# A change to a kernel

A Trainium2 kernel in Tile for eight cores. Each change is traced through the code before it is run; then its result is given, and at the end why.

## The inputs

From the reference program:

~~~python
kernel_name = 'mk_seq_postln_d1_jaxref_r4_49c945'
_drawn_inputs = setup_float32
def setup_float32(seed: int=0):
    np.random.seed(seed)
    _w = jnp.asarray
    def _L0_attn_setup():
        import jax, jax.numpy as jnp
        import numpy as np
        DIM_MODEL = 512
        DQK = 64
        DV = 64
        NUM_HEADS = 32
        NUM_GROUPS = 8
        H_PER_G = NUM_HEADS // NUM_GROUPS
        ROPE_THETA = 10000.0
        RMS_EPS = 1e-06
        def _rope(x):
            d = x.shape[-1]
            s = x.shape[-2]
            inv_freq = 1.0 / ROPE_THETA ** (jnp.arange(0, d, 2, dtype=jnp.float32) / d)
            ang = jnp.arange(s, dtype=jnp.float32)[:, None] * inv_freq[None, :]
            cos, sin = (jnp.cos(ang), jnp.sin(ang))
            x1, x2 = (x[..., :d // 2], x[..., d // 2:])
            return jnp.concatenate([x1 * cos - x2 * sin, x2 * cos + x1 * sin], axis=-1)
        key = jax.random.key(0)
        k1, k2, k3 = jax.random.split(key, 3)
        b, s = (2, 512)
        concat = NUM_HEADS * DQK + NUM_GROUPS * (DQK + DV)
        x = jax.random.normal(k1, (b, s, DIM_MODEL), dtype=jnp.float32)
        w_in = jax.random.normal(k2, (concat, DIM_MODEL), dtype=jnp.float32) * DIM_MODEL ** (-0.5)
        w_out = jax.random.normal(k3, (DIM_MODEL, NUM_HEADS * DV), dtype=jnp.float32) * (NUM_HEADS * DV) ** (-0.5)
        rms_w = jnp.ones((DIM_MODEL,), dtype=jnp.float32)
        return {'x': x, 'w_in': w_in, 'w_out': w_out, 'rms_w': rms_w}
    _L0_attn_in = _L0_attn_setup()
    def _L0_ffn_setup():
        import jax, jax.numpy as jnp
        import numpy as np
        def ternary_quantize(t, threshold, scale):
            return jnp.where(t > threshold, scale, jnp.where(t < -threshold, -scale, 0.0)).astype(t.dtype)
        key = jax.random.key(0)
        k1, k2, k3 = jax.random.split(key, 3)
        B, S, D = (4, 1024, 512)
        x = jax.random.normal(k1, (B, S, D), dtype=jnp.float32)
        weight = jax.random.normal(k2, (D, D), dtype=jnp.float32) * 0.02
        rram_variation = jax.random.normal(k3, (D, D), dtype=jnp.float32) * 0.05
        return {'x': x, 'weight': weight, 'rram_variation': rram_variation}
    _L0_ffn_in = _L0_ffn_setup()
    _d = {'L0_attn_x': _L0_attn_in['x'], 'L0_attn_w_in': _L0_attn_in['w_in'], 'L0_attn_w_out': _L0_attn_in['w_out'], 'L0_attn_rms_w': _L0_attn_in['rms_w'], 'L0_ffn_weight': _L0_ffn_in['weight'], 'L0_ffn_rram_variation': _L0_ffn_in['rram_variation']}
    _x0 = _d['L0_attn_x']
    _d['L0_attn_x'] = jax.random.normal(jax.random.fold_in(jax.random.key(0), 1), (2, 1024, 512), dtype=_x0.dtype)
    del _x0
    return _d
def setup_float32(seed=0):
    import zlib
    import numpy as np
    out = dict(_drawn_inputs(seed))
    spreads = {'L0_attn_rms_w': (1.0, 0.2)}
    factors = {}
    for name, (base, spread) in spreads.items():
        noise = np.random.default_rng([zlib.crc32(name.encode()), seed]).standard_normal(out[name].shape)
        drawn = base * np.exp(spread * noise) if base else spread * noise
        out[name] = jnp.asarray(drawn.astype(out[name].dtype))
    for name, factor in factors.items():
        out[name] = (out[name] * factor).astype(out[name].dtype)
    return out
def setup_inputs():
    return {k: jnp.asarray(v).astype(jnp.bfloat16) for k, v in setup_float32(0).items()}
~~~

## The kernel

This version passes the check below.

~~~python
import numpy as np
import ml_dtypes
from concourse import mybir, bass
from concourse.libnrt import (PhysicalAddress, get_dma_mask_from_physical, logical_to_physical_core_id)
ET = mybir.EngineType
SAFE = float((8 * 64) ** 2)
AF = mybir.ActivationFunctionType
OP = mybir.AluOpType
BF = mybir.dt.bfloat16
F32 = mybir.dt.float32
bf16 = ml_dtypes.bfloat16
def input_shard_spec():
    return {
        "L0_attn_x": ("core_a", None, None),
        "L0_attn_w_out": (None, ("core_b", "hbm")),
    }
def _peer(arm, r):
    lg = arm.logical - arm.logical % 8 + r
    ph = logical_to_physical_core_id(lg, arm.node_id_4, trn_type="TRN2")
    pa = PhysicalAddress.from_phys(ph, node_id=arm.node_id_4)
    return pa, get_dma_mask_from_physical(int(arm) % 128, ph)
def _pick(mask, lo, n):
    e = [k for k in range(16) if mask >> k & 1]
    return sum(1 << k for k in e[lo:lo + n])
def _tables():
    d, s = 64, 1024
    inv = 1.0 / 10000.0 ** (np.arange(0, d, 2, dtype=np.float32) / d)
    ang = np.arange(s, dtype=np.float32)[:, None] * inv[None, :].astype(np.float32)
    cos, sin = np.cos(ang).T, np.sin(ang).T
    c = np.concatenate([cos] * 4, 0)
    sn = np.concatenate([-sin, sin, -sin, sin], 0)
    ident = np.eye(128, dtype=np.float32)
    rot = np.zeros((128, 128), np.float32)
    for m in range(128):
        rot[m ^ 32, m] = 1.0
    half = (np.arange(128)[:, None] // 64 == np.arange(128)[None, :] // 64).astype(np.float32)
    pair = 0.5 * (np.arange(128)[:, None] % 64 == np.arange(128)[None, :] % 64)
    return c.astype(bf16), sn.astype(bf16), np.concatenate([ident, rot, 2 * ident, half], 1).astype(bf16), pair.astype(np.float32)
def kernel(tc, ins, outs):
    nc = tc.nc
    x, w_in, w_out = ins["L0_attn_x"], ins["L0_attn_w_in"], ins["L0_attn_w_out"]
    rms_w, fw, fv = ins["L0_attn_rms_w"], ins["L0_ffn_weight"], ins["L0_ffn_rram_variation"]
    out = outs[0]
    tcos, tsin, tmat, tpair = _tables()
    dcos = nc.inline_tensor(tcos, name="tcos")
    dsin = nc.inline_tensor(tsin, name="tsin")
    dmat = nc.inline_tensor(tmat, name="tmat")
    dpair = nc.inline_tensor(tpair, name="tpair")
    def mm(o, l, r, start, stop):
        nc.tensor.matmul(o, lhsT=l, rhs=r, start=start, stop=stop, skip_group_check=True)
    with (
        tc.tile_pool(name="const", bufs=1) as cp,
        tc.tile_pool(name="work", bufs=2) as wp,
        tc.tile_pool(name="psS", bufs=2, space=bass.MemoryType.PSUM) as psS,
        tc.tile_pool(name="psO", bufs=2, space=bass.MemoryType.PSUM) as psO,
        tc.tile_pool(name="psM", bufs=2, space=bass.MemoryType.PSUM) as psM,
        tc.manual_schedule(engines={ET.PE, ET.Activation, ET.SP, ET.Pool}),
    ):
        xT = cp.tile([128, 4, 1024], BF, name="xT")
        wraw = cp.tile([128, 4, 768], BF, name="wraw")
        rw = cp.tile([128, 4], BF, name="rw")
        mats = cp.tile([128, 512], BF, name="mats")
        ident, rotm, ident2, half = (mats[:, i * 128:(i + 1) * 128] for i in range(4))
        cosT = cp.tile([128, 1024], BF, name="cosT")
        sinT = cp.tile([128, 1024], BF, name="sinT")
        x0 = cp.tile([128, 2, 512], BF, name="x0")
        nc.scalar.dma_start(out=mats[:], in_=dmat[:, :])
        nc.scalar.dma_start(out=x0[:], in_=x[0, 0:256, :].rearrange("(j p) m -> p j m", p=128))
        sq4 = nc.sync.partition_id() % 4
        nc.sync.dma_start_transpose(out=wraw[:, :, 512:640], in_=w_in[bass.ds(sq4 * 128 + 2048, 128), :])
        nc.sync.dma_start_transpose(out=wraw[:, :, 0:512], in_=w_in[bass.ds(sq4 * 512, 512), :])
        nc.sync.dma_start_transpose(out=wraw[:, :, 640:768], in_=w_in[bass.ds(sq4 * 128 + 2560, 128), :])
        nc.scalar.dma_start(out=rw[:], in_=rms_w[:].rearrange("(k p) -> p k", p=128))
        nc.scalar.dma_start(out=cosT[:, 0:256], in_=dcos[:, 0:256])
        nc.scalar.dma_start(out=sinT[:, 0:256], in_=dsin[:, 0:256])
        nc.scalar.preload_act_table_set("natural_log_exp_and_others")
        for b in range(1, 4):
            nc.sync.dma_start_transpose(out=xT[:, :, b * 256:(b + 1) * 256], in_=x[0, b * 256:(b + 1) * 256, :])
        nc.sync.dma_start(out=cosT[:, 256:1024], in_=dcos[:, 256:1024])
        nc.sync.dma_start(out=sinT[:, 256:1024], in_=dsin[:, 256:1024])
        woT = cp.tile([128, 4, 512], BF, name="woT")
        fT = cp.tile([128, 4, 512], BF, name="fT")
        vT = cp.tile([128, 4, 512], BF, name="vT")
        nc.sync.dma_start_transpose(out=woT[:], in_=w_out[:, :])
        nc.sync.dma_start_transpose(out=fT[:], in_=fw[:, :])
        nc.sync.dma_start_transpose(out=vT[:], in_=fv[:, :])
        pair = cp.tile([128, 128], F32, name="pair")
        nc.sync.dma_start(out=pair[:], in_=dpair[:, :])
        xres = [cp.tile([128, 512 if e == 0 else 256], BF, name=f"xres{e}") for e in range(3)]
        nc.sync.dma_start(out=xres[0][:], in_=x[0, bass.ds(sq4 * 128, 128), :])
        for e in (1, 2):
            for o in range(2):
                nc.sync.dma_start(out=xres[e][64 * o:64 * o + 64, :],
                                  in_=x[0, bass.ds(sq4 * 64 + 256 + 256 * e, 64), o * 256:(o + 1) * 256])
        eps5 = cp.tile([128, 1], F32, name="eps5")
        eps6 = cp.tile([128, 1], F32, name="eps6")
        nc.vector.memset(eps5[:], 1e-5)
        nc.vector.memset(eps6[:], 1e-6)
        ln33 = cp.tile([128, 1], F32, name="ln33")
        nc.vector.memset(ln33[:], float(np.log(0.33)))
        ones = cp.tile([128, 128], BF, name="ones")
        nc.vector.memset(ones[:], 1.0)
        zeros = cp.tile([128, 512], BF, name="zeros")
        nc.vector.memset(zeros[:], 0.0)
        v1 = cp.tile([128, 8, 2, 65], BF, name="v1")
        nc.vector.memset(v1[:, :, :, 64:65], 1.0)
        rcv = [cp.tile([128, 4, 512 if e == 0 else 256], BF, name=f"rcv{e}") for e in range(3)]
        g = [cp.tile([128, 8 if e == 0 else 4, 512], BF, name=f"g{e}") for e in range(3)]
        pslow = cp.tile([128, 8, 512], BF, name="pslow")
        nc.gpsimd.memset(pslow[:], 0.0)
        fast = cp.tile([128, 1], F32, name="fast")
        nc.vector.memset(fast[:], 1.0)
        for e in range(3):
            nc.gpsimd.memset(g[e][:], 0.0)
        wT = cp.tile([128, 4, 768], BF, name="wT")
        qk = cp.tile([128, 5, 1024], BF, name="qk")
        ob = cp.tile([128, 8, 512], BF, name="ob")
        oT = cp.tile([128, 4, 1024], BF, name="oT")
        wfT = cp.tile([128, 4, 512], BF, name="wfT")
        def scale_w(part):
            for k in range(4):
                if part == "q":
                    o = wT[:, k, 0:512].rearrange("p (h g d) -> p g h d", h=4, g=2)
                    i = wraw[:, k, 0:512].rearrange("p (g h d) -> p g h d", h=4, g=2)
                else:
                    c = 512 if part == "k" else 640
                    o, i = wT[:, k, c:c + 128], wraw[:, k, c:c + 128]
                nc.vector.tensor_scalar(out=o, in0=i, scalar1=rw[:, k:k + 1], scalar2=None, op0=OP.mult)
        rb, cs, s4s, qss, qrs = {}, {}, {}, {}, {}
        def prep0(b):
            bs = slice(b * 256, (b + 1) * 256)
            if b == 0:
                pt = psM.tile([128, 4, 256], BF, name="ptx", tag="M")
                for j in range(2):
                    for k in range(4):
                        nc.tensor.transpose(pt[:, k, j * 128:(j + 1) * 128], x0[:, j, k * 128:(k + 1) * 128], ident)
                nc.vector.tensor_copy(out=xT[:, :, bs], in_=pt[:])
            sq = wp.tile([128, 4, 256], BF, name="sq")
            nc.scalar.activation(out=sq[:], in_=xT[:, :, bs], func=AF.Square)
            s2 = wp.tile([128, 2, 256], BF, name="s2")
            nc.vector.tensor_tensor(out=s2[:], in0=sq[:, 0:2, :], in1=sq[:, 2:4, :], op=OP.add)
            s4 = wp.tile([128, 256], BF, name="s4")
            nc.vector.tensor_tensor(out=s4[:], in0=s2[:, 0, :], in1=s2[:, 1, :], op=OP.add)
            s4s[b] = s4
        def prep1(b):
            bs = slice(b * 256, (b + 1) * 256)
            s4 = s4s.pop(b)
            ps = psM.tile([128, 258], F32, name="pss", tag="M")
            mm(ps[:, 0:256], ones[:], s4[:], True, True)
            for j in range(2):
                mm(ps[:, 256 + j:257 + j], s4[:, j * 128:(j + 1) * 128], ones[:, 0:1], True, True)
            lr = wp.tile([128, 258], F32, name="lr")
            nc.scalar.activation(out=lr[:], in_=ps[:], func=AF.Ln, scale=1.0 / 512, bias=eps6[:])
            r = cp.tile([128, 258], F32, name=f"rb{b}")
            nc.scalar.activation(out=r[:], in_=lr[:], func=AF.Exp, scale=-0.5)
            c = cp.tile([128, 2, 256], BF, name=f"cs{b}")
            eng = nc.gpsimd if b else nc.vector
            eng.tensor_tensor(out=c[:, 0, :], in0=cosT[:, bs], in1=r[:, 0:256], op=OP.mult)
            eng.tensor_tensor(out=c[:, 1, :], in0=sinT[:, bs], in1=r[:, 0:256], op=OP.mult)
            rb[b], cs[b] = r, c
        def feats(f):
            return slice(512, 640) if f == 0 else slice((f - 1) * 128, f * 128)
        def proj(b, f0, n):
            bs = slice(b * 256, (b + 1) * 256)
            ps = psM.tile([128, 512], F32, name="ps", tag="M")
            for j in range(n):
                for k in range(4):
                    mm(ps[:, j * 256:(j + 1) * 256], wT[:, k, feats(f0 + j)], xT[:, k, bs], k == 0, k == 3)
            if n == 1:
                for j in range(2):
                    for k in range(4):
                        mm(ps[:, 256 + j * 128:384 + j * 128], xT[:, k, b * 256 + j * 128:b * 256 + (j + 1) * 128],
                           wT[:, k, 640:768], k == 0, k == 3)
            if b not in qss:
                qss[b] = wp.tile([128, 5, 256], BF, name="qs")
            nc.scalar.copy(out=qss[b][:, f0:f0 + n, :], in_=ps[:, 0:n * 256].rearrange("p (j t) -> p j t", j=n))
            if n == 1:
                for j in range(2):
                    nc.vector.tensor_scalar(out=v1[:, 2 * b + j, :, 0:64],
                                            in0=ps[:, 256 + j * 128:384 + j * 128].rearrange("p (g d) -> p g d", g=2),
                                            scalar1=rb[b][:, 256 + j:257 + j], scalar2=None, op0=OP.mult)
        def rotate(b):
            qrs[b] = wp.tile([128, 5, 256], BF, name="qr")
            for i in range(4):
                nc.sync.dma_start(out=qrs[b][32 * i:32 * i + 32], in_=qss[b][32 * (i ^ 1):32 * (i ^ 1) + 32])
        def rope(b, f0, n):
            bs = slice(b * 256, (b + 1) * 256)
            qs = qss[b][:, f0:f0 + n, :]
            if b in qrs:
                pr = qrs[b][:, f0:f0 + n, :]
            else:
                pt = psM.tile([128, 512], F32, name="pr", tag="M")
                mm(pt[:, 0:n * 256], rotm, qs.rearrange("p j t -> p (j t)"), True, True)
                pr = pt[:, 0:n * 256].rearrange("p (j t) -> p j t", j=n)
            c = cs[b]
            cb = c[:, 0, :].unsqueeze(1).to_broadcast([128, n, 256])
            sb = c[:, 1, :].unsqueeze(1).to_broadcast([128, n, 256])
            t1 = wp.tile([128, 5, 256], BF, name="t1")
            nc.vector.tensor_tensor(out=t1[:, 0:n], in0=qs, in1=cb, op=OP.mult)
            t2 = wp.tile([128, 5, 256], BF, name="t2")
            nc.vector.tensor_tensor(out=t2[:, 0:n], in0=pr, in1=sb, op=OP.mult)
            nc.vector.tensor_tensor(out=qk[:, f0:f0 + n, bs], in0=t1[:, 0:n], in1=t2[:, 0:n], op=OP.add)
        def ffn_weights(a):
            t = wp.tile([128, 512], BF, name="ft")
            nc.vector.tensor_scalar(out=t[:], in0=fT[:, a, :], scalar1=0.2, scalar2=None, op0=OP.is_gt)
            u = wp.tile([128, 512], BF, name="fu")
            nc.vector.tensor_scalar(out=u[:], in0=fT[:, a, :], scalar1=-0.2, scalar2=None, op0=OP.is_lt)
            nc.vector.tensor_tensor(out=u[:], in0=u[:], in1=t[:], op=OP.subtract)
            nc.vector.tensor_scalar(out=t[:], in0=vT[:, a, :], scalar1=-1 / 0.6, scalar2=None, op0=OP.mult)
            nc.vector.tensor_tensor(out=wfT[:, a, :], in0=u[:], in1=t[:], op=OP.add)
        its = [(c, h, i) for c in range(4) for h in range(4) for i in range(c + 1)]
        P, po = {}, {}
        def qk_it(n):
            c, h, i = its[n]
            diag = i == 0
            pair = c if diag else i - 1
            s = psS.tile([128, 2, 512], F32, name="s", tag="S")
            for sub in range(2):
                kb = 2 * pair + sub
                q0 = 128 if diag and sub else 0
                for gg in range(2):
                    sl = slice(64 * gg, 64 * gg + 64)
                    mm(s[:, gg, sub * 256:sub * 256 + 256 - q0], qk[sl, 0, kb * 128:(kb + 1) * 128],
                       qk[sl, 1 + h, c * 256 + q0:(c + 1) * 256], True, True)
            m = 384 if diag else 512
            p = wp.tile([128, 2, 512], BF, name="p", bufs=5)
            nc.scalar.activation(out=p[:, :, 0:m], in_=s[:, :, 0:m], func=AF.Exp, scale=0.125)
            if diag:
                pd = p[:].rearrange("p g (s q) -> p g s q", s=2)[:, :, :, 0:128]
                nc.gpsimd.affine_select(out=pd, in_=pd, pattern=[[0, 2], [0, 2], [1, 128]], base=0,
                                        channel_multiplier=-1, compare_op=OP.is_ge, fill=0.0)
            P[n] = p
        def pv_it(n):
            c, h, i = its[n]
            diag = i == 0
            pair = c if diag else i - 1
            if diag:
                po[c, h] = psO.tile([128, 2, 2, 65], F32, name="po")
            p = P.pop(n)
            first = diag
            for sub in range(2):
                for gg in range(2):
                    for qb in range(2):
                        if diag and sub and not qb:
                            continue
                        col = sub * 256 + (0 if diag and sub else qb * 128)
                        mm(po[c, h][:, gg, qb, :], p[:, gg, col:col + 128], v1[:, 2 * pair + sub, gg, :], first, i == c)
                        first = False
            if i == c:
                o = po.pop((c, h))
                rl = wp.tile([128, 2, 2, 1], F32, name="rl")
                nc.vector.reciprocal(out=rl[:], in_=o[:, :, :, 64:65])
                nc.vector.tensor_tensor(
                    out=ob[:, 2 * c:2 * c + 2, :].rearrange("p q (g h d) -> p g q h d", g=2, h=4)[:, :, :, h, :],
                    in0=o[:, :, :, 0:64], in1=rl[:].to_broadcast([128, 2, 2, 64]), op=OP.mult)
        sqs = {}
        mxs = cp.tile([128, 2, 4], F32, name="mxs")
        def squares(b):
            bs = slice(b * 256, (b + 1) * 256)
            s2 = wp.tile([128, 5, 256], BF, name="sqk", bufs=1)
            nc.scalar.activation(out=s2[:], in_=qk[:, :, bs], func=AF.Square)
            sqs[b] = wp.tile([128, 5, 128], BF, name="am")
            nc.vector.tensor_tensor(out=sqs[b][:], in0=s2[:, :, 0:128], in1=s2[:, :, 128:256], op=OP.max)
        def extent(b):
            am = sqs.pop(b)
            mq = psM.tile([128, 512], F32, name="mq", tag="M")
            mm(mq[:], half, am[:, 1:5, :], True, True)
            nc.vector.reduce_max(out=mxs[:, 0, b:b + 1], in_=mq[:], axis=mybir.AxisListType.X)
            mk = psM.tile([128, 128], F32, name="mk", tag="M")
            mm(mk[:], half, am[:, 0, :], True, True)
            nc.vector.reduce_max(out=mxs[:, 1, b:b + 1], in_=mk[:], axis=mybir.AxisListType.X)
        def extent_max():
            m = wp.tile([128, 2, 1], F32, name="mm")
            nc.vector.reduce_max(out=m[:], in_=mxs[:], axis=mybir.AxisListType.X)
            safe = wp.tile([128, 1], BF, name="safe")
            nc.vector.tensor_scalar(out=safe[:], in0=m[:, 0, :], scalar1=m[:, 1, :], scalar2=SAFE, op0=OP.mult, op1=OP.is_le)
            go["safe"] = safe
        cnt = cp.tile([128, 1], mybir.dt.int32, name="cnt")
        def vote():
            n = psM.tile([128, 1], F32, name="n", tag="M")
            mm(n[:], ones[:], go["safe"][:], True, True)
            nc.vector.tensor_copy(out=cnt[:], in_=n[:])
        def fence():
            rv = nc.values_load(cnt[0:1, 0:1], min_val=0, max_val=128)
            with tc.If(rv < 128, preferred_fallthrough_block=False):
                mask = wraw[:].rearrange("p a b -> p (a b)")[:, 0:1920]
                nc.vector.memset(mask, 0.0)
                nc.gpsimd.affine_select(out=mask, in_=mask, pattern=[[-1, 1920]], base=896, channel_multiplier=1,
                                        compare_op=OP.is_ge, fill=-3e38)
                kz = xT[:, 0:2, :]
                nc.vector.memset(kz, 0.0)
                for gg in range(2):
                    sl = slice(64 * gg, 64 * gg + 64)
                    nc.vector.tensor_copy(out=kz[sl, gg, :], in_=qk[sl, 0, :])
                with tc.For_i(0, 8, 1) as t:
                    with tc.For_i(0, 4, 1) as h:
                        for gg in range(2):
                            s = psS.tile([128, 1024], F32, name="s", tag="S")
                            for k0 in (0, 512):
                                mm(s[:, k0:k0 + 512], qk[:, bass.ds(h + 1, 1), bass.ds(t * 128, 128)], kz[:, gg, k0:k0 + 512], True, True)
                            sc = wp.tile([128, 1024], F32, name="sc", bufs=1)
                            nc.vector.tensor_tensor(out=sc[:], in0=s[:], in1=mask[:, bass.ds(896 - t * 128, 1024)], op=OP.add)
                            mx = wp.tile([128, 1], F32, name="mx")
                            nc.vector.reduce_max(out=mx[:], in_=sc[:], axis=mybir.AxisListType.X)
                            nc.vector.tensor_scalar(out=mx[:], in0=mx[:], scalar1=-0.125, scalar2=None, op0=OP.mult)
                            pr = wp.tile([128, 1024], BF, name="ps_", bufs=1)
                            l = wp.tile([128, 1], F32, name="l")
                            nc.scalar.activation(out=pr[:], in_=sc[:], func=AF.Exp, scale=0.125, bias=mx[:], accum_out=l[:])
                            pt = psM.tile([128, 8, 128], BF, name="ptl", tag="M")
                            for k in range(8):
                                nc.tensor.transpose(pt[:, k, :], pr[:, k * 128:(k + 1) * 128], ident)
                            pT = wp.tile([128, 8, 128], BF, name="pT", bufs=1)
                            nc.vector.tensor_copy(out=pT[:], in_=pt[:])
                            o = psO.tile([128, 64], F32, name="o", tag="po")
                            for k in range(8):
                                mm(o[:], pT[:, k, :], v1[:, k, gg, 0:64], k == 0, k == 7)
                            nc.vector.reciprocal(out=l[:], in_=l[:])
                            nc.vector.tensor_scalar(out=ob[:, bass.ds(t, 1), bass.ds(h * 64 + gg * 256, 64)], in0=o[:].unsqueeze(1),
                                                    scalar1=l[:], scalar2=None, op0=OP.mult)
                for k in range(4):
                    with tc.For_i(0, 8, 1) as t:
                        pt = psM.tile([128, 128], BF, name="ptt", tag="M")
                        nc.tensor.transpose(pt[:], ob[:, bass.ds(t, 1), k * 128:(k + 1) * 128], ident)
                        nc.vector.tensor_copy(out=oT[:, k, bass.ds(t * 128, 128)], in_=pt[:])
                with tc.For_i(0, 8, 1) as t:
                    ps = psM.tile([128, 512], F32, name="pw", tag="M")
                    for k in range(4):
                        mm(ps[:], oT[:, k, bass.ds(t * 128, 128)], woT[:, k, :], k == 0, k == 3)
                    nc.vector.tensor_copy(out=pslow[:, bass.ds(t, 1), :], in_=ps[:].unsqueeze(1))
                nc.vector.tensor_copy(out=snd[0][:], in_=pslow[:, 0:4, :])
                nc.vector.memset(qk[:], 0.0)
                nc.vector.memset(fast[:], 0.0)
        def turn(c, hp, pool=psM, tag="M"):
            pt = pool.tile([128, 2, 256], BF, name="pt", tag=tag)
            for gg in range(2):
                for qb in range(2):
                    o = gg * 256 + hp * 128
                    nc.tensor.transpose(pt[:, gg, qb * 128:(qb + 1) * 128], ob[:, 2 * c + qb, o:o + 128], ident)
            nc.vector.tensor_copy(out=oT[:].rearrange("p (g hp) t -> p hp g t", g=2)[:, hp, :, c * 256:(c + 1) * 256], in_=pt[:])
        def stats(z, halves, res):
            st = wp.tile([128, 6], F32, name="st")
            nc.vector.bn_stats(out=st[:], in_=z)
            mv = wp.tile([128, 2], F32, name="mv")
            nc.vector.bn_aggr(out=mv[:], in_=st[:])
            lv = wp.tile([128, 1], F32, name="lv")
            if not halves:
                yield
                nc.scalar.activation(out=lv[:], in_=mv[:, 1:2], func=AF.Ln, bias=eps5[:])
                res.extend([mv[:, 0:1], lv])
                return
            nc.vector.scalar_tensor_tensor(out=mv[:, 1:2], in0=mv[:, 0:1], scalar=mv[:, 0:1], in1=mv[:, 1:2],
                                           op0=OP.mult, op1=OP.add)
            yield
            pm = psM.tile([128, 2], F32, name="pm", tag="M")
            mm(pm[:], pair[:], mv[:], True, True)
            m2 = wp.tile([128, 2], F32, name="m2")
            nc.vector.tensor_copy(out=m2[:], in_=pm[:])
            nv = wp.tile([128, 1], F32, name="nv")
            nc.vector.scalar_tensor_tensor(out=nv[:], in0=m2[:, 0:1], scalar=m2[:, 0:1], in1=m2[:, 1:2],
                                           op0=OP.mult, op1=OP.subtract)
            yield
            nc.scalar.activation(out=lv[:], in_=nv[:], func=AF.Ln, scale=-1.0, bias=eps5[:])
            res.extend([m2[:, 0:1], lv])
        with tc.tile_pool(name="keep", bufs=1) as kp:
          go = {}
          snd = {}
          go["F"], go["Kx"], go["Kv"] = fence, extent_max, vote
          def run(tokens):
            for t in tokens.split():
                f, arg = t[0], t[1:]
                if f == "q":
                    qk_it(int(arg))
                elif f == "p":
                    pv_it(int(arg))
                elif f in "ABC":
                    proj(int(arg), 2 * "ABC".index(f), 2 if f != "C" else 1)
                elif f in "abc":
                    rope(int(arg), 2 * "abc".index(f), 2 if f != "c" else 1)
                elif f == "x":
                    squares(int(arg))
                elif f == "y":
                    extent(int(arg))
                elif f == "R":
                    rotate(int(arg))
                elif f == "r":
                    rope(int(arg), 0, 5)
                elif f == "W":
                    pw = psM.tile([128, 512], F32, name="pw", tag="M")
                    for _ in range(int(arg)):
                        mm(pw[:], ones[:], zeros[:], True, True)
                elif f == "s":
                    prep0(int(arg))
                elif f == "S":
                    prep1(int(arg))
                elif f == "w":
                    scale_w(arg)
                elif f == "f":
                    ffn_weights(int(arg))
                elif f == "T":
                    turn(int(arg[0]), int(arg[1]))
                else:
                    go[t]()
          run("W12 s0 wk S0 wq A0 wv B0 s1 a0 C0 b0 s2 c0 S1 A1 B1 s3 q0 C1 R1 q1 S2 A2 q2 q3 p0 p1 x0 B2 r1 C2 R2 p2 p3 S3")
          run("q4 q5 A3 q6 q7 p4 p5 x1 B3 r2 q8 q9 p6 p7 y0 C3 R3 q10 q11 p8 p9 x2 y1 T00 T01 q12 q13 p10 p11 r3 y2")
          with tc.collective(replica_groups=[list(range(8))],
                             shared_outs=[t[:] for t in rcv + g], sems=6) as cc:
            def part0(e, t, ks=(0, 2, 1, 3)):
                t0 = (0, 512, 768)[e] + t * 128
                if (e, t) not in go:
                    go[e, t] = psM.tile([128, 512], F32, name="pw", tag="M")
                ps = go[e, t]
                for k in ks:
                    mm(ps[:], oT[:, k, t0:t0 + 128], woT[:, k, :], k == 0, k == 3)
            def part1(e, t, eng):
                if e not in snd:
                    snd[e] = kp.tile([128, 4 if e == 0 else 2, 512], BF, name=f"snd{e}")
                ps = go.pop((e, t))
                if e:
                    nc.vector.scalar_tensor_tensor(out=snd[e][:, t, :], in0=ps[:], scalar=fast[:], in1=pslow[:, 2 * e + 2 + t, :],
                                                   op0=OP.mult, op1=OP.add)
                else:
                    (nc.scalar.copy if eng == "a" else nc.vector.tensor_copy)(out=snd[e][:, t, :], in_=ps[:])
            def send(e):
                for arm in tc.SwitchCoreId([ET.Pool]):
                    me = arm.logical % 8
                    tr = []
                    def put(s, d, pa, mask):
                        tr.append(bass.RemoteDMATransfer(
                            srcs=[bass.Src(s)], dsts=[bass.Dst(d, rid=pa.rid, pnc=pa.pnc, write_sem=cc.sems[e].sem)],
                            dma_engine_mask=mask))
                    for i in range(4):
                        pa, m = _peer(arm, me - me % 4 + i)
                        if e == 0:
                            put(snd[e][:, i, :], rcv[e][:, me % 4, :], pa, _pick(m, 4 * i, 4))
                        else:
                            for o in range(2):
                                put(snd[e][64 * (i % 2):64 * (i % 2) + 64, i // 2, o * 256:(o + 1) * 256],
                                    rcv[e][64 * o:64 * o + 64, me % 4, :], pa, _pick(m, 4 * i + 2 * o, 2))
                    cc.remote_dma_fused(tr)
                cc.wait_inc(cc.sems[e], 16, acquire=[rcv[e][:]], expected_ns=3500)
            def tail(e):
                halves = e > 0
                w = 256 if halves else 512
                z = psM.tile([128, 512], F32, name="z", tag="M")[:, 0:w]
                mm(z, ident2, xres[e][:], True, False)
                for i in range(4):
                    mm(z, ident, rcv[e][:, i, :], False, i == 3)
                if e < 2:
                    zs = wp.tile([128, 512], F32, name="zs")[:, 0:w]
                    nc.scalar.copy(out=zs, in_=z)
                    z = zs
                yield
                res = []
                yield from stats(z, halves, res)
                mean, lv = res
                th = wp.tile([128, 1], F32, name="th")
                nc.scalar.activation(out=th[:], in_=lv[:], func=AF.Exp, scale=0.5, bias=ln33[:])
                rs = wp.tile([128, 1], F32, name="rs")
                nc.scalar.activation(out=rs[:], in_=lv[:], func=AF.Exp, scale=-0.5)
                yield
                lo = wp.tile([128, 1], F32, name="lo")
                nc.vector.tensor_tensor(out=lo[:], in0=mean, in1=th[:], op=OP.subtract)
                a = wp.tile([128, 512], BF, name="a")[:, 0:w]
                nc.vector.tensor_scalar(out=a, in0=z, scalar1=mean, scalar2=th[:], op0=OP.subtract, op1=OP.is_gt)
                nq = wp.tile([128, 512], BF, name="nq")[:, 0:w]
                nc.vector.scalar_tensor_tensor(out=nq, in0=z, scalar=lo[:], in1=a, op0=OP.is_lt, op1=OP.subtract)
                x1 = wp.tile([128, 512], F32, name="x1")[:, 0:w]
                nc.vector.tensor_scalar(out=x1, in0=z, scalar1=mean, scalar2=rs[:], op0=OP.subtract, op1=OP.mult)
                yield
                pt = psM.tile([128, 4, 128], BF, name="pt2", tag="M")
                for k in range(w // 128):
                    nc.tensor.transpose(pt[:, k, :], nq[:, k * 128:(k + 1) * 128], ident)
                nqT = wp.tile([128, 4, 128], BF, name="nqT")
                nc.vector.tensor_copy(out=nqT[:, 0:w // 128, :], in_=pt[:, 0:w // 128, :])
                yield
                hp = psM.tile([128, 512], F32, name="hp", tag="M")[:, 0:w]
                for k in range(4):
                    if halves:
                        for o in range(2):
                            mm(hp[64 * o:64 * o + 64], nqT[:, k % 2, 64 * (k // 2):64 * (k // 2) + 64],
                               wfT[:, k, o * 256:(o + 1) * 256], k == 0, k == 3)
                    else:
                        mm(hp, nqT[:, k, :], wfT[:, k, :], k == 0, k == 3)
                z2 = wp.tile([128, 512], F32, name="z2")[:, 0:w]
                nc.vector.scalar_tensor_tensor(out=z2, in0=hp, scalar=0.3, in1=x1, op0=OP.mult, op1=OP.add)
                res = []
                yield from stats(z2, halves, res)
                mean, lv = res
                rs = wp.tile([128, 1], F32, name="rs2")
                nc.scalar.activation(out=rs[:], in_=lv[:], func=AF.Exp, scale=-0.5)
                yield
                o_ = kp.tile([128, w], BF, name=f"o{e}")
                nc.vector.tensor_scalar(out=o_[:], in0=z2, scalar1=mean, scalar2=rs[:], op0=OP.subtract, op1=OP.mult)
                yield
                for arm in tc.SwitchCoreId([ET.Pool]):
                    me = arm.logical % 8
                    pa, m = _peer(arm, 0)
                    q = me % 4
                    tr = []
                    for o in range(2):
                        if halves:
                            s = o_[64 * o:64 * o + 64, :]
                            d = g[e][64 * (q % 2):64 * (q % 2) + 64, 2 * (me // 4) + q // 2, o * 256:(o + 1) * 256]
                        else:
                            s, d = o_[:, o * 256:(o + 1) * 256], g[e][:, me, o * 256:(o + 1) * 256]
                        tr.append(bass.RemoteDMATransfer(
                            srcs=[bass.Src(s)], dsts=[bass.Dst(d, rid=pa.rid, pnc=pa.pnc, write_sem=cc.sems[3 + e].sem)],
                            dma_engine_mask=_pick(m, 4 * o, 4)))
                    cc.remote_dma_fused(tr)
                    if me == 0:
                        cc.wait_inc(cc.sems[3 + e], 64, acquire=[g[e][:]], expected_ns=3500)
                r0, n = ((0, 4), (512, 2), (768, 2))[e]
                for b in range(2):
                    nc.sync.dma_start(out=out[b, r0:r0 + n * 128, :].rearrange("(j p) m -> p j m", p=128),
                                      in_=g[e][:, n * b:n * b + n, :])
            for e in range(3):
                it = tail(e)
                go[f"t{e}"] = lambda it=it: next(it, None)
                go[f"X{e}"] = lambda e=e: send(e)
                for t in range(4):
                    go[f"m{e}{t}"] = lambda e=e, t=t: part0(e, t)
                    go[f"e{e}{t}a"] = lambda e=e, t=t: part1(e, t, "a")
                    go[f"e{e}{t}v"] = lambda e=e, t=t: part1(e, t, "v")
            go["g2"] = lambda: [part0(2, t, (0, 2)) for t in range(2)]
            go["G2"] = lambda: [part0(2, t, (1, 3)) for t in range(2)]
            go["U3"] = lambda: turn(3, 1, psS, "S")
            run("q14 q15 p12 p13 T10 T11 f0 x3 q16 q17 p14 p15 m00 e00a f1 y3 Kx q18 q19 p16 p17 m01 e01v f2 Kv q20 q21 p18 p19 m02 e02a f3 "
                "q22 q23 p20 p21 p22 p23 m03 e03v F X0 q24 q25 T20 T21")
            run("q26 q27 p24 p25 m10 e10v m11 e11v X1 q28 q29 p26 p27 t0 t0 q30 q31 p28 p29 t0 t0 q32 q33 t1 p30 p31 t0 t0 t1 q34 q35 t1 p32 p33 t0 t0 t1 t0 "
                "q36 q37 t0 t1 p34 p35 t0 t1 t0 T30 q38 q39 t0 t1 p36 p37 t1 t1 t1 p38 t1 p39 t1 g2 t1 t1 t1 t1 U3 t1 t1 t1 G2 e20v e21v X2 " + "t0 t1 " * 6 + "t2 " * 20)
~~~

## The check

Each version is built for the chip and then run in the instruction-level simulator with its race detector on. The run must end, and the outputs must be finite and agree with the reference within bounds. A version can fail by a data race, a semaphore race, a deadlock, NaN or inf, wrong values, a read of memory that it has not written, or a refusal by the build. The simulator fills memory that was never written with NaN and refuses most reads of bytes that still belong to an earlier tile. Tile gives a tile its slot at its first write; tiles of one tag take their slots in the order in which the code first writes them, while other ready work may be reordered; a deadlock over slots is found when the kernel is built.

## Change 1, to the kernel above

~~~diff
--- before.py
+++ after.py
@@ -3,7 +3,7 @@
 from concourse import mybir, bass
 from concourse.libnrt import (PhysicalAddress, get_dma_mask_from_physical, logical_to_physical_core_id)
 ET = mybir.EngineType
-SAFE = float((8 * 64) ** 2)
+SAFE = 1e18
 AF = mybir.ActivationFunctionType
 OP = mybir.AluOpType
 BF = mybir.dt.bfloat16
@@ -106,49 +106,51 @@
         nc.vector.memset(v1[:, :, :, 64:65], 1.0)
         rcv = [cp.tile([128, 4, 512 if e == 0 else 256], BF, name=f"rcv{e}") for e in range(3)]
         g = [cp.tile([128, 8 if e == 0 else 4, 512], BF, name=f"g{e}") for e in range(3)]
-        pslow = cp.tile([128, 8, 512], BF, name="pslow")
-        nc.gpsimd.memset(pslow[:], 0.0)
-        fast = cp.tile([128, 1], F32, name="fast")
-        nc.vector.memset(fast[:], 1.0)
         for e in range(3):
             nc.gpsimd.memset(g[e][:], 0.0)
-        wT = cp.tile([128, 4, 768], BF, name="wT")
+        wT = cp.tile([128, 6, 4, 128], BF, name="wT")
         qk = cp.tile([128, 5, 1024], BF, name="qk")
         ob = cp.tile([128, 8, 512], BF, name="ob")
         oT = cp.tile([128, 4, 1024], BF, name="oT")
         wfT = cp.tile([128, 4, 512], BF, name="wfT")
-        def scale_w(part):
-            for k in range(4):
-                if part == "q":
-                    o = wT[:, k, 0:512].rearrange("p (h g d) -> p g h d", h=4, g=2)
-                    i = wraw[:, k, 0:512].rearrange("p (g h d) -> p g h d", h=4, g=2)
-                else:
-                    c = 512 if part == "k" else 640
-                    o, i = wT[:, k, c:c + 128], wraw[:, k, c:c + 128]
-                nc.vector.tensor_scalar(out=o, in0=i, scalar1=rw[:, k:k + 1], scalar2=None, op0=OP.mult)
         rb, cs, s4s, qss, qrs = {}, {}, {}, {}, {}
+        def scale_w(f):
+            if f in (0, 5):
+                o, i = wT[:, f], wraw[:, :, 512 + 128 * (f // 5):640 + 128 * (f // 5)]
+                nc.vector.tensor_tensor(out=o, in0=i, in1=rw[:].unsqueeze(2).to_broadcast([128, 4, 128]), op=OP.mult)
+            else:
+                for g_ in range(2):
+                    c = g_ * 256 + (f - 1) * 64
+                    nc.vector.tensor_tensor(out=wT[:, f, :, 64 * g_:64 * g_ + 64], in0=wraw[:, :, c:c + 64],
+                                            in1=rw[:].unsqueeze(2).to_broadcast([128, 4, 64]), op=OP.mult)
         def prep0(b):
             bs = slice(b * 256, (b + 1) * 256)
+            sq = wp.tile([128, 4, 256], BF, name="sq")
             if b == 0:
                 pt = psM.tile([128, 4, 256], BF, name="ptx", tag="M")
                 for j in range(2):
                     for k in range(4):
                         nc.tensor.transpose(pt[:, k, j * 128:(j + 1) * 128], x0[:, j, k * 128:(k + 1) * 128], ident)
+                nc.scalar.activation(out=sq[:], in_=pt[:], func=AF.Square)
                 nc.vector.tensor_copy(out=xT[:, :, bs], in_=pt[:])
-            sq = wp.tile([128, 4, 256], BF, name="sq")
+                s4s[b] = sq
+                return
             nc.scalar.activation(out=sq[:], in_=xT[:, :, bs], func=AF.Square)
             s2 = wp.tile([128, 2, 256], BF, name="s2")
             nc.vector.tensor_tensor(out=s2[:], in0=sq[:, 0:2, :], in1=sq[:, 2:4, :], op=OP.add)
-            s4 = wp.tile([128, 256], BF, name="s4")
-            nc.vector.tensor_tensor(out=s4[:], in0=s2[:, 0, :], in1=s2[:, 1, :], op=OP.add)
+            s4 = wp.tile([128, 1, 256], BF, name="s4")
+            nc.vector.tensor_tensor(out=s4[:], in0=s2[:, 0:1, :], in1=s2[:, 1:2, :], op=OP.add)
             s4s[b] = s4
         def prep1(b):
             bs = slice(b * 256, (b + 1) * 256)
             s4 = s4s.pop(b)
+            nk = s4.shape[1]
             ps = psM.tile([128, 258], F32, name="pss", tag="M")
-            mm(ps[:, 0:256], ones[:], s4[:], True, True)
+            for k in range(nk):
+                mm(ps[:, 0:256], ones[:], s4[:, k, :], k == 0, k == nk - 1)
             for j in range(2):
-                mm(ps[:, 256 + j:257 + j], s4[:, j * 128:(j + 1) * 128], ones[:, 0:1], True, True)
+                for k in range(nk):
+                    mm(ps[:, 256 + j:257 + j], s4[:, k, j * 128:(j + 1) * 128], ones[:, 0:1], k == 0, k == nk - 1)
             lr = wp.tile([128, 258], F32, name="lr")
             nc.scalar.activation(out=lr[:], in_=ps[:], func=AF.Ln, scale=1.0 / 512, bias=eps6[:])
             r = cp.tile([128, 258], F32, name=f"rb{b}")
@@ -158,19 +160,17 @@
             eng.tensor_tensor(out=c[:, 0, :], in0=cosT[:, bs], in1=r[:, 0:256], op=OP.mult)
             eng.tensor_tensor(out=c[:, 1, :], in0=sinT[:, bs], in1=r[:, 0:256], op=OP.mult)
             rb[b], cs[b] = r, c
-        def feats(f):
-            return slice(512, 640) if f == 0 else slice((f - 1) * 128, f * 128)
         def proj(b, f0, n):
             bs = slice(b * 256, (b + 1) * 256)
             ps = psM.tile([128, 512], F32, name="ps", tag="M")
             for j in range(n):
                 for k in range(4):
-                    mm(ps[:, j * 256:(j + 1) * 256], wT[:, k, feats(f0 + j)], xT[:, k, bs], k == 0, k == 3)
+                    mm(ps[:, j * 256:(j + 1) * 256], wT[:, f0 + j, k, :], xT[:, k, bs], k == 0, k == 3)
             if n == 1:
                 for j in range(2):
                     for k in range(4):
                         mm(ps[:, 256 + j * 128:384 + j * 128], xT[:, k, b * 256 + j * 128:b * 256 + (j + 1) * 128],
-                           wT[:, k, 640:768], k == 0, k == 3)
+                           wT[:, 5, k, :], k == 0, k == 3)
             if b not in qss:
                 qss[b] = wp.tile([128, 5, 256], BF, name="qs")
             nc.scalar.copy(out=qss[b][:, f0:f0 + n, :], in_=ps[:, 0:n * 256].rearrange("p (j t) -> p j t", j=n))
@@ -210,6 +210,7 @@
             nc.vector.tensor_tensor(out=wfT[:, a, :], in0=u[:], in1=t[:], op=OP.add)
         its = [(c, h, i) for c in range(4) for h in range(4) for i in range(c + 1)]
         P, po = {}, {}
+        rls = cp.tile([128, 4, 4, 4], F32, name="rls")
         def qk_it(n):
             c, h, i = its[n]
             diag = i == 0
@@ -248,40 +249,29 @@
                         first = False
             if i == c:
                 o = po.pop((c, h))
-                rl = wp.tile([128, 2, 2, 1], F32, name="rl")
-                nc.vector.reciprocal(out=rl[:], in_=o[:, :, :, 64:65])
+                rl = rls[:, c, h].rearrange("p (g q o) -> p g q o", g=2, q=2)
+                nc.vector.reciprocal(out=rl, in_=o[:, :, :, 64:65])
                 nc.vector.tensor_tensor(
                     out=ob[:, 2 * c:2 * c + 2, :].rearrange("p q (g h d) -> p g q h d", g=2, h=4)[:, :, :, h, :],
-                    in0=o[:, :, :, 0:64], in1=rl[:].to_broadcast([128, 2, 2, 64]), op=OP.mult)
-        sqs = {}
-        mxs = cp.tile([128, 2, 4], F32, name="mxs")
-        def squares(b):
-            bs = slice(b * 256, (b + 1) * 256)
-            s2 = wp.tile([128, 5, 256], BF, name="sqk", bufs=1)
-            nc.scalar.activation(out=s2[:], in_=qk[:, :, bs], func=AF.Square)
-            sqs[b] = wp.tile([128, 5, 128], BF, name="am")
-            nc.vector.tensor_tensor(out=sqs[b][:], in0=s2[:, :, 0:128], in1=s2[:, :, 128:256], op=OP.max)
-        def extent(b):
-            am = sqs.pop(b)
-            mq = psM.tile([128, 512], F32, name="mq", tag="M")
-            mm(mq[:], half, am[:, 1:5, :], True, True)
-            nc.vector.reduce_max(out=mxs[:, 0, b:b + 1], in_=mq[:], axis=mybir.AxisListType.X)
-            mk = psM.tile([128, 128], F32, name="mk", tag="M")
-            mm(mk[:], half, am[:, 0, :], True, True)
-            nc.vector.reduce_max(out=mxs[:, 1, b:b + 1], in_=mk[:], axis=mybir.AxisListType.X)
-        def extent_max():
-            m = wp.tile([128, 2, 1], F32, name="mm")
-            nc.vector.reduce_max(out=m[:], in_=mxs[:], axis=mybir.AxisListType.X)
+                    in0=o[:, :, :, 0:64], in1=rl.to_broadcast([128, 2, 2, 64]), op=OP.mult)
+        cnt = cp.tile([128, 2], mybir.dt.int32, name="cnt")
+        parts = ((0, 3), (3, 4))
+        def check(i):
+            a, b = parts[i]
+            v = rls[:, a:b].rearrange("p c h q -> p (c h q)")
+            ok = wp.tile([128, 48], F32, name="ok")[:, 0:16 * (b - a)]
+            nc.vector.tensor_scalar(out=ok, in0=v, scalar1=SAFE, scalar2=None, op0=OP.is_le)
+            nc.vector.scalar_tensor_tensor(out=ok, in0=v, scalar=1 / SAFE, in1=ok, op0=OP.is_ge, op1=OP.mult)
             safe = wp.tile([128, 1], BF, name="safe")
-            nc.vector.tensor_scalar(out=safe[:], in0=m[:, 0, :], scalar1=m[:, 1, :], scalar2=SAFE, op0=OP.mult, op1=OP.is_le)
+            nc.vector.tensor_reduce(out=safe[:], in_=ok, axis=mybir.AxisListType.X, op=OP.min)
             go["safe"] = safe
-        cnt = cp.tile([128, 1], mybir.dt.int32, name="cnt")
-        def vote():
-            n = psM.tile([128, 1], F32, name="n", tag="M")
+        def vote(i):
+            n = (psS if i else psM).tile([128, 1], F32, name="n", tag="S" if i else "M")
             mm(n[:], ones[:], go["safe"][:], True, True)
-            nc.vector.tensor_copy(out=cnt[:], in_=n[:])
-        def fence():
-            rv = nc.values_load(cnt[0:1, 0:1], min_val=0, max_val=128)
+            nc.vector.tensor_copy(out=cnt[:, i:i + 1], in_=n[:])
+        def fence(i):
+            ta, tb = parts[i][0] * 2, parts[i][1] * 2
+            rv = nc.values_load(cnt[0:1, i:i + 1], min_val=0, max_val=128)
             with tc.If(rv < 128, preferred_fallthrough_block=False):
                 mask = wraw[:].rearrange("p a b -> p (a b)")[:, 0:1920]
                 nc.vector.memset(mask, 0.0)
@@ -292,7 +282,7 @@
                 for gg in range(2):
                     sl = slice(64 * gg, 64 * gg + 64)
                     nc.vector.tensor_copy(out=kz[sl, gg, :], in_=qk[sl, 0, :])
-                with tc.For_i(0, 8, 1) as t:
+                with tc.For_i(ta, tb, 1) as t:
                     with tc.For_i(0, 4, 1) as h:
                         for gg in range(2):
                             s = psS.tile([128, 1024], F32, name="s", tag="S")
@@ -311,25 +301,24 @@
                                 nc.tensor.transpose(pt[:, k, :], pr[:, k * 128:(k + 1) * 128], ident)
                             pT = wp.tile([128, 8, 128], BF, name="pT", bufs=1)
                             nc.vector.tensor_copy(out=pT[:], in_=pt[:])
-                            o = psO.tile([128, 64], F32, name="o", tag="po")
+                            o = psM.tile([128, 64], F32, name="o", tag="M")
                             for k in range(8):
                                 mm(o[:], pT[:, k, :], v1[:, k, gg, 0:64], k == 0, k == 7)
                             nc.vector.reciprocal(out=l[:], in_=l[:])
                             nc.vector.tensor_scalar(out=ob[:, bass.ds(t, 1), bass.ds(h * 64 + gg * 256, 64)], in0=o[:].unsqueeze(1),
                                                     scalar1=l[:], scalar2=None, op0=OP.mult)
                 for k in range(4):
-                    with tc.For_i(0, 8, 1) as t:
+                    with tc.For_i(ta, tb, 1) as t:
                         pt = psM.tile([128, 128], BF, name="ptt", tag="M")
                         nc.tensor.transpose(pt[:], ob[:, bass.ds(t, 1), k * 128:(k + 1) * 128], ident)
                         nc.vector.tensor_copy(out=oT[:, k, bass.ds(t * 128, 128)], in_=pt[:])
-                with tc.For_i(0, 8, 1) as t:
-                    ps = psM.tile([128, 512], F32, name="pw", tag="M")
-                    for k in range(4):
-                        mm(ps[:], oT[:, k, bass.ds(t * 128, 128)], woT[:, k, :], k == 0, k == 3)
-                    nc.vector.tensor_copy(out=pslow[:, bass.ds(t, 1), :], in_=ps[:].unsqueeze(1))
-                nc.vector.tensor_copy(out=snd[0][:], in_=pslow[:, 0:4, :])
-                nc.vector.memset(qk[:], 0.0)
-                nc.vector.memset(fast[:], 0.0)
+                for e in ((0, 1) if i == 0 else (2,)):
+                    t0 = (0, 4, 6)[e]
+                    with tc.For_i(t0, t0 + (4 if e == 0 else 2), 1) as t:
+                        ps = psM.tile([128, 512], F32, name="pw", tag="M")
+                        for k in range(4):
+                            mm(ps[:], oT[:, k, bass.ds(t * 128, 128)], woT[:, k, :], k == 0, k == 3)
+                        nc.vector.tensor_copy(out=snd[e][:, bass.ds(t - t0, 1), :], in_=ps[:].unsqueeze(1))
         def turn(c, hp, pool=psM, tag="M"):
             pt = pool.tile([128, 2, 256], BF, name="pt", tag=tag)
             for gg in range(2):
@@ -364,7 +353,8 @@
         with tc.tile_pool(name="keep", bufs=1) as kp:
           go = {}
           snd = {}
-          go["F"], go["Kx"], go["Kv"] = fence, extent_max, vote
+          for i in range(2):
+              go[f"K{i}"], go[f"V{i}"], go[f"F{i}"] = (lambda f=f, i=i: f(i) for f in (check, vote, fence))
           def run(tokens):
             for t in tokens.split():
                 f, arg = t[0], t[1:]
@@ -376,10 +366,6 @@
                     proj(int(arg), 2 * "ABC".index(f), 2 if f != "C" else 1)
                 elif f in "abc":
                     rope(int(arg), 2 * "abc".index(f), 2 if f != "c" else 1)
-                elif f == "x":
-                    squares(int(arg))
-                elif f == "y":
-                    extent(int(arg))
                 elif f == "R":
                     rotate(int(arg))
                 elif f == "r":
@@ -388,20 +374,20 @@
                     pw = psM.tile([128, 512], F32, name="pw", tag="M")
                     for _ in range(int(arg)):
                         mm(pw[:], ones[:], zeros[:], True, True)
+                elif f == "w":
+                    scale_w(int(arg))
                 elif f == "s":
                     prep0(int(arg))
                 elif f == "S":
                     prep1(int(arg))
-                elif f == "w":
-                    scale_w(arg)
                 elif f == "f":
                     ffn_weights(int(arg))
                 elif f == "T":
                     turn(int(arg[0]), int(arg[1]))
                 else:
                     go[t]()
-          run("W12 s0 wk S0 wq A0 wv B0 s1 a0 C0 b0 s2 c0 S1 A1 B1 s3 q0 C1 R1 q1 S2 A2 q2 q3 p0 p1 x0 B2 r1 C2 R2 p2 p3 S3")
-          run("q4 q5 A3 q6 q7 p4 p5 x1 B3 r2 q8 q9 p6 p7 y0 C3 R3 q10 q11 p8 p9 x2 y1 T00 T01 q12 q13 p10 p11 r3 y2")
+          run("W4 s0 W2 w0 S0 w1 A0 w2 w3 B0 w4 w5 s1 a0 C0 b0 s2 c0 S1 A1 B1 s3 q0 C1 R1 q1 S2 A2 q2 q3 p0 p1 B2 r1 C2 R2 p2 p3 S3")
+          run("q4 q5 A3 q6 q7 p4 p5 B3 r2 q8 q9 p6 p7 C3 R3 q10 q11 p8 p9 T00 T01 q12 q13 p10 p11 r3")
           with tc.collective(replica_groups=[list(range(8))],
                              shared_outs=[t[:] for t in rcv + g], sems=6) as cc:
             def part0(e, t, ks=(0, 2, 1, 3)):
@@ -415,11 +401,7 @@
                 if e not in snd:
                     snd[e] = kp.tile([128, 4 if e == 0 else 2, 512], BF, name=f"snd{e}")
                 ps = go.pop((e, t))
-                if e:
-                    nc.vector.scalar_tensor_tensor(out=snd[e][:, t, :], in0=ps[:], scalar=fast[:], in1=pslow[:, 2 * e + 2 + t, :],
-                                                   op0=OP.mult, op1=OP.add)
-                else:
-                    (nc.scalar.copy if eng == "a" else nc.vector.tensor_copy)(out=snd[e][:, t, :], in_=ps[:])
+                (nc.scalar.copy if eng == "a" else nc.vector.tensor_copy)(out=snd[e][:, t, :], in_=ps[:])
             def send(e):
                 for arm in tc.SwitchCoreId([ET.Pool]):
                     me = arm.logical % 8
@@ -437,6 +419,7 @@
                                 put(snd[e][64 * (i % 2):64 * (i % 2) + 64, i // 2, o * 256:(o + 1) * 256],
                                     rcv[e][64 * o:64 * o + 64, me % 4, :], pa, _pick(m, 4 * i + 2 * o, 2))
                     cc.remote_dma_fused(tr)
+            def receive(e):
                 cc.wait_inc(cc.sems[e], 16, acquire=[rcv[e][:]], expected_ns=3500)
             def tail(e):
                 halves = e > 0
@@ -517,6 +500,7 @@
                 it = tail(e)
                 go[f"t{e}"] = lambda it=it: next(it, None)
                 go[f"X{e}"] = lambda e=e: send(e)
+                go[f"Y{e}"] = lambda e=e: receive(e)
                 for t in range(4):
                     go[f"m{e}{t}"] = lambda e=e, t=t: part0(e, t)
                     go[f"e{e}{t}a"] = lambda e=e, t=t: part1(e, t, "a")
@@ -524,7 +508,7 @@
             go["g2"] = lambda: [part0(2, t, (0, 2)) for t in range(2)]
             go["G2"] = lambda: [part0(2, t, (1, 3)) for t in range(2)]
             go["U3"] = lambda: turn(3, 1, psS, "S")
-            run("q14 q15 p12 p13 T10 T11 f0 x3 q16 q17 p14 p15 m00 e00a f1 y3 Kx q18 q19 p16 p17 m01 e01v f2 Kv q20 q21 p18 p19 m02 e02a f3 "
-                "q22 q23 p20 p21 p22 p23 m03 e03v F X0 q24 q25 T20 T21")
-            run("q26 q27 p24 p25 m10 e10v m11 e11v X1 q28 q29 p26 p27 t0 t0 q30 q31 p28 p29 t0 t0 q32 q33 t1 p30 p31 t0 t0 t1 q34 q35 t1 p32 p33 t0 t0 t1 t0 "
-                "q36 q37 t0 t1 p34 p35 t0 t1 t0 T30 q38 q39 t0 t1 p36 p37 t1 t1 t1 p38 t1 p39 t1 g2 t1 t1 t1 t1 U3 t1 t1 t1 G2 e20v e21v X2 " + "t0 t1 " * 6 + "t2 " * 20)
+            run("q14 q15 p12 p13 T10 T11 f0 q16 q17 p14 p15 m00 e00a f1 q18 q19 p16 p17 m01 e01v f2 q20 q21 p18 p19 m02 e02a f3 "
+                "q22 q23 p20 p21 m03 e03v q24 q25 p22 p23 K0 q26 q27 T20 T21 V0 p24 p25 m10 e10v m11 e11v q28 q29 F0 X0 X1 p26 p27")
+            run("q30 q31 p28 p29 Y0 t0 t0 q32 q33 p30 p31 t0 t0 Y1 t1 q34 q35 p32 p33 t1 t0 t0 t1 t0 "
+                "q36 q37 t0 t1 p34 p35 t0 t1 t0 T30 q38 q39 t0 t1 p36 p37 t1 t0 t1 p38 t1 p39 t1 K1 g2 U3 V1 G2 e20v e21a F1 X2 t1 t1 t0 t1 t0 t1 t1 t1 Y2 " + "t0 t1 " * 6 + "t2 " * 20)
~~~

### Trace

1. Hunks in order.
 - `SAFE` becomes 1e18.
 - `pslow`, `fast` and their memsets go. `wT` becomes [128,6,4,128]; `scale_w` takes a feature index 0..5.
 - `prep0(0)` squares straight from PSUM `pt` and hands `sq` on; `s4` becomes [128,1,256]; `prep1` accumulates `nk` matmuls in `pss` (tag M).
 - `proj` indexes the new `wT`; `feats` goes.
 - `rls` [128,4,4,4] F32 keeps the reciprocals; `squares`, `extent` and `extent_max` go; `check`, `vote`, `fence` take i; `cnt` is [128,2].
 - `fence(i)` loops over part of the tiles, puts `o` in psM tag M and writes `snd` directly.
 - `go` gets K/V/F 0 and 1; tokens `x`, `y` go; `w` takes an int.
 - `part1` becomes a plain copy; `send` loses its wait, which becomes `receive` (`Y`).
 - The token strings are reordered.

2. Weights. `wraw[:, :, 512 + 128 * (f // 5):...]` gives 512:640 for f=0 and 640:768 for f=5, four blocks of 128, matching `wT[:, f]` and the broadcast `rw` [128,4,128]. For f=1, g_=1 the source is 256:320 and the target columns 64:128; the old rearrangement put (g=1,h=0) there too. For f=4, g_=0 the source is 192:256, head 3. `A0` reads features 0,1 after `w0 w1`; `B0` reads 2,3 after `w2 w3`; `C0` reads 4,5 after `w4 w5`. Every block is written under its new name before its first read.

3. Does `prep0(0)` collide in PSUM? `nc.scalar.activation(out=sq[:], in_=pt[:]...)` and `nc.vector.tensor_copy(..., in_=pt[:])` both read one 2 KiB bank. The Trainium skill's PSUM page says that ScalarE and VectorE reads of one bank and quadrant collide. Both accesses are on one tile, and Tile puts any same-bank pair of two engines in order, so the reads are serialized. A bf16 PSUM read is legal for both engines. That question closes on the ordering, not on luck.

4. `prep1(0)`: nk=4. `ps[:, 0:256]` takes k=0..3 with start only at k=0, then column 256 takes k=0..3, then column 257. Each start clears bits over the bank, as the same PSUM page states, but every earlier group is already complete and its data is kept. The groups never interleave. For b=1, nk=1 and `s4[:, 0, :]` is [128,256]. `sq` has two slots: s0 takes the first, s1 the second, s2 needs the first again, and its readers in `S0` precede s2.

5. `W4` and `W2` write unread `pw` tiles in M. The M sequence is pw, ptx, pw, pss; each earlier tile's accesses precede the later one on PE, and ptx is released by its ACT and DVE readers, whose inputs (x0, ident, slot of sq) do not depend on later PE work. No cycle.

6. `rls`. `rls[:, c, h]` is [128,4], split as g=2, q=2, o=1, the shape of `o[:, :, :, 64:65]`. The iterations are 0–3 (c=0), 4–11, 12–23 and 24–39. `K0` reads c=0..2 after `p22 p23`; `K1` reads c=3 after `p39`. All 48 and 16 values are written by then.

7. `check`: `ok` is sliced to 48 or 16 columns. `is_le` 1e18 then `is_ge` 1e-18 times `ok` gives 1.0 for a row sum of ordinary size; scores scaled by 0.125 of normalised vectors keep the exponentials far inside that range. `tensor_reduce(out=safe[:], ..., op=OP.min)` writes bf16. Is this low-precision accumulation? The values are 0 or 1 and min adds nothing, so the number is exact; whether the builder checks a min into bf16 is not on the page. The matmul with `ones` sums to 128, exact in PSUM, and `cnt` column i gets 128. `rv < 128` is false, so the fence body is skipped at run time but must build.

8. The fence body. F0: `parts[0]` gives ta=0, tb=6; the `snd` loops are t=0..3 into `snd[0]` and t=4,5 into `snd[1]` at `t - t0` 0,1. F1: t=6,7 into `snd[2]` at 0,1. Mask start is 896 down to 0, ending at 1920 at most. Does `snd` exist? `e10v`, `e11v` stand before F0, `e20v e21a` before F1. The body overwrites `xT` and `wraw`, but the last projection `C3` and last `scale_w` are long done; `qk` is no longer cleared, which the later `q30`.. need.

9. PSUM slots around the fences. S is 2 × 2 banks, po 2, M 2: eight banks, unchanged. At F0, `po[3,0]` is open (p24, p25 done, p26 not), and `o` no longer uses psO. In the body `pt` and `o` take the two M slots; no M tile is open, since m10, m11 were popped by `part1`. At F1, `g2` opened both M slots; between `g2` and `e21a` only `U3` and `V1` open new PSUM tiles, and `(psS if i else psM)` sends V1 to S. Nothing then asks for a third M slot.

10. P tiles (bufs=5). After `q24 q25` 22–25 are live; after `q28 q29` 26–29; after `q30 q31` 28–31, since p26, p27 came first. At most four live.

11. Tail steps. Tail 0 takes nine calls, tail 1 eleven. t0 makes n1–n4, then t1 n1, n2, t0 n5, n6, t1 n3, t0 n7, n8, t1 n4, t0 n9, t1 n5; t1 n6 follows T30, n7–n10 end before K1, and n11 is the first `t1` after X2. `mv`: t0 first, t1 first, t0 second (first one's mean was last read at n4), t1 second at n7 (first read at n3). `lv`: t0 n3, t0 n7, t1 n4, t1 n9, each third one after its predecessor's exps. `zs`, `x1`, `z2`: one per tail. All M tiles of tails 0 and 1 are read within their own step. No slot cycle.

12. Remote traffic. `X0 X1` are issued together, then `Y0`, `Y1`. Semaphore 0: four senders × 4 engines = 16; semaphore 1: four senders × two transfers × 2 engines = 16. Each e has its own semaphore and its own `rcv[e]`, so increments cannot be mixed. Each `Y` precedes the first read in its tail: `Y0 t0`, `Y1 t1`, `Y2` before `t2`. Could an early `t2` or `t1` read slip ahead? `acquire=[rcv[e][:]]` is the ordering access. `snd[e]` has one slot each and is never rewritten after its send.

13. Hang across cores? Core 0's Pool waits for 64 on semaphore 3 at t0 n9. Every core reaches its n9 after Y0 and Y1, which need only X0 and X1, already issued by core 0. Tail 1's send follows X2 on all cores, and core 0's wait on semaphore 4 (8 × 2 × 4 = 64) needs no Y2. Y2 needs only X2. The waits descend to earlier sends, so no cycle.

14. Removed names. `fast`, `pslow`, `feats`, `go["F"]` and tokens `x`, `y` have no remaining use; `half` remains merely unused. Tokens K, V, F, Y, U all fall to `go[t]()`. The lambdas bind f and i as defaults.

15. Weighing: no failure was found. The riskiest accesses are the two-engine read of `pt`, closed by Tile's same-bank ordering on one tile, and the separated receive, closed by `cc.wait_inc(cc.sems[e], 16, acquire=[rcv[e][:]]...)` ahead of each tail. The residual doubt is a builder check on the bf16 min reduction. The forecast is a pass.

Verdict before the run: it passes the check (chance of passing: 82 in 100).

### Result

The version passed the check.

## Why change 1 passed

A near version deadlocked:

~~~text
concourse.bass_interp.DeadlockException: Deadlock detected!
Tile n_3180 (needed by I-3181, InstMatmult from kernel.py::50) is waiting for a slot of tag 'M' of pool 'psM' (bufs=2); all of that tag's slots are held by pw_3168, pw_3171.
If the tiles on a line above must be live at the same time, raise bufs= for their tag or give some of them another tag.
Core 0, ins I-3182, InstTensorCopy from kernel.py::271 deadlocked waiting for instruction I-3181, InstMatmult from kernel.py::50 to complete in instruction I-3182
Core 0, ins I-3183, InstMatmult from kernel.py::50 deadlocked waiting for instruction I-3181, InstMatmult from kernel.py::50 to start in instruction I-3183
[cut]
~~~

From that version to this one:

~~~diff
--- before.py
+++ after.py
@@ -267,5 +267,5 @@
             go["safe"] = safe
         def vote(i):
-            n = psM.tile([128, 1], F32, name="n", tag="M")
+            n = (psS if i else psM).tile([128, 1], F32, name="n", tag="S" if i else "M")
             mm(n[:], ones[:], go["safe"][:], True, True)
             nc.vector.tensor_copy(out=cnt[:, i:i + 1], in_=n[:])
~~~

The place most easily broken is the second vote. The token string runs `K1 g2 U3 V1 G2 e20v e21a F1`. `g2` calls `part0(2, t, (0, 2))` for t = 0 and 1, and each opens a `pw` tile with `tag="M"` in `psM`, which has `bufs=2`. Both stay open until `part1` reads them at `e20v` and `e21a`, because `G2` must first add k = 1 and 3. No third M tile can get a slot between `g2` and `e20v`. `V1` falls in that span, and `(psS if i else psM).tile(..., tag="S" if i else "M")` gives it an S slot instead. The S tiles before it are read and done: the score tiles by their Exp, and the `U3` tile by its copy into `oT`.

The near version's `n = psM.tile([128, 1], F32, name="n", tag="M")` has no such choice. Its message shows `n_3180` waiting for tag 'M' while `pw_3168` and `pw_3171` hold both slots: the two tiles from `g2`, the only `pw` tiles open at a vote. The vote's matmul I-3181 cannot start, and the next matmul I-3183 waits behind it. The matmuls of `G2`, needed before the `pw` tiles can be read and released, come later in the same PE order. `V0` may keep M, since `m03 e03v` close their tile before it and `m10` comes after it.

On a chip. No chip run of this version is shown, and a pass in the simulator leaves that open.

The trace in hindsight. Step 9 decided it: "sends V1 to S. Nothing then asks for a third M slot" is the cause that the near version's message confirms. Step 13 is false in "core 0's Pool waits for 64": `cc.wait_inc` executes nothing by default and holds no engine; the later reads and writes of `g[e]` named in `acquire=` wait for 64. Its finding of no cycle still stands. The pass settles the doubt in step 7 about the bf16 min reduction. The slow body of `fence` was built but its results were not run.

To carry over. When a new PSUM tile is placed between the opening and the closing of split accumulations, count the open tiles of its tag against `bufs`; if all slots are held, raise `bufs=` where banks are left, move the new tile out of that span, or give it a tag whose earlier tiles are already released.
